# Retuning the dense-destination tally path: two more quads handled densely, six tallies a round split between the scalar and vector engines, and a repacked scratch layout

A Trainium2 kernel in raw Bass, reviewed for correctness before it was run.

## The reference

~~~python
import numpy as np
import jax
import jax.numpy as jnp
def _softmax(x, axis=-1):
    return jax.nn.softmax(x, axis=axis)
def _gelu(x):
    return jax.nn.gelu(x, approximate=True)
def _silu(x):
    return jax.nn.silu(x)
def _sigmoid(x):
    return jax.nn.sigmoid(x)
def _layernorm(x, axis=-1, eps=1e-05):
    m = jnp.mean(x, axis=axis, keepdims=True)
    v = jnp.var(x, axis=axis, keepdims=True)
    return (x - m) / jnp.sqrt(v + eps)
def _scatter_add(tgt, idx, src, axis=0):
    return tgt.at[idx].add(src)
def _segment_sum(src, seg, n):
    return jax.ops.segment_sum(src, seg, n)
kernel_name = 'mk_gnn_preln_d1_gnn_r8_ac0864'
def setup_inputs(seed: int=0):
    np.random.seed(seed)
    _w = jnp.asarray
    def _rec_inputs():
        import jax
        import jax.numpy as jnp
        _gk = jax.random.key(seed)
        x = -0.0005121 + 1.001 * jax.random.normal(jax.random.fold_in(_gk, 1), (12500, 64), jnp.float32)
        src = jax.random.randint(jax.random.fold_in(_gk, 2), (200000,), 0, 12500, jnp.int32)
        dst = jnp.minimum((12500 * jax.random.uniform(jax.random.fold_in(_gk, 3), (200000,)) ** 2.0).astype(jnp.int32), 99999)
        _o = jnp.argsort(dst, stable=True)
        src = src[_o]
        dst = dst[_o]
        return (x, src, dst)
    x, src, dst = _rec_inputs()
    def _L0_gnn_setup():
        import jax, jax.numpy as jnp
        import numpy as np
        N_NODES = 6250
        N_EDGES = 100000
        D_FEAT = 64
        D_HID = 128
        key = jax.random.key(seed)
        k_hid, k_w1, k_w2, k_src, k_dst = jax.random.split(key, 5)
        hid = jax.random.normal(k_hid, (N_NODES, D_FEAT), dtype=jnp.float32)
        W1 = jax.random.normal(k_w1, (2 * D_FEAT, D_HID), dtype=jnp.float32) * (1.0 / np.sqrt(2 * D_FEAT))
        b1 = jnp.zeros((D_HID,), dtype=jnp.float32)
        W2 = jax.random.normal(k_w2, (D_HID, D_FEAT), dtype=jnp.float32) * (1.0 / np.sqrt(D_HID))
        b2 = jnp.zeros((D_FEAT,), dtype=jnp.float32)
        src_idx = jax.random.randint(k_src, (N_EDGES,), 0, N_NODES, dtype=jnp.int64 if jax.config.jax_enable_x64 else jnp.int32)
        dst_idx = jax.random.randint(k_dst, (N_EDGES,), 0, N_NODES, dtype=jnp.int64 if jax.config.jax_enable_x64 else jnp.int32)
        return {'hid': hid, 'W1': W1, 'b1': b1, 'W2': W2, 'b2': b2, 'src_idx': src_idx, 'dst_idx': dst_idx}
    _L0_gnn_all = _L0_gnn_setup()
    _L0_gnn_in = {k: v for k, v in _L0_gnn_all.items() if k in ('W1', 'b1', 'W2', 'b2')}
    del _L0_gnn_all
    return {'x': x, 'src': src, 'dst': dst, 'L0_gnn_W1': _L0_gnn_in['W1'], 'L0_gnn_b1': _L0_gnn_in['b1'], 'L0_gnn_W2': _L0_gnn_in['W2'], 'L0_gnn_b2': _L0_gnn_in['b2']}
def reference(x, src, dst, L0_gnn_W1, L0_gnn_b1, L0_gnn_W2, L0_gnn_b2):
    import jax
    import jax.numpy as jnp
    def _L0_gnn_ref(hid, W1, b1, W2, b2, src_idx, dst_idx):
        import jax, jax.numpy as jnp
        import numpy as np
        N_NODES = 6250
        N_EDGES = 100000
        D_FEAT = 64
        D_HID = 128
        n_nodes = hid.shape[0]
        e = jnp.concatenate([hid[src_idx], hid[dst_idx]], axis=1)
        m = jax.nn.relu(e @ W1 + b1) @ W2 + b2
        s = jax.ops.segment_sum(m, dst_idx, num_segments=n_nodes)
        cnt = jax.ops.segment_sum(jnp.ones((m.shape[0],), dtype=m.dtype), dst_idx, num_segments=n_nodes)
        return s / jnp.maximum(cnt, 1.0)[:, None]
    h = jnp.maximum(_layernorm(x, axis=-1), 0.0)
    x = x + _L0_gnn_ref(h, L0_gnn_W1, L0_gnn_b1, L0_gnn_W2, L0_gnn_b2, src, dst)
    return x
_drawn_inputs = setup_inputs
def setup_inputs(seed=0):
    import zlib
    import numpy as np
    out = dict(_drawn_inputs(seed))
    spreads = {'L0_gnn_b1': (0.0, 0.1), 'L0_gnn_b2': (0.0, 0.1)}
    factors = {}
    for name, (base, spread) in spreads.items():
        noise = np.random.default_rng([zlib.crc32(name.encode()), seed]).standard_normal(out[name].shape)
        drawn = base * np.exp(spread * noise) if base else spread * noise
        out[name] = jnp.asarray(drawn.astype(out[name].dtype))
    for name, factor in factors.items():
        out[name] = (out[name] * factor).astype(out[name].dtype)
    return out
~~~

## The kernel before

This version passed the check below.

Parts that the change does not touch are left out, as marked.

~~~python
import math
from contextlib import ExitStack
import concourse.bass as bass
from concourse import mybir
F32 = mybir.dt.float32
BF16 = mybir.dt.bfloat16
I32 = mybir.dt.int32
ALU = mybir.AluOpType
U16 = mybir.dt.uint16
ACT = mybir.ActivationFunctionType
AX = mybir.AxisListType
NODES, FEAT, HID, EDGES = 12500, 64, 128, 200000
EPS = 1e-5
NP = 125
NT = NODES // NP
PAIRS = NT // 2
SPLIT = 112
UNIT = 4
UNITS = -(-PAIRS // UNIT)
LOADS = (0, 1, 3, 6, 9, UNITS)
STAGES, HS = 4, 2
WIN = 128
QE = 512
QUADS = -(-EDGES // QE)
FULL = EDGES // QE
REST = EDGES - FULL * QE
CHUNKS = -(-EDGES // 128)
QT = -(-QUADS // 128)
RAW, RAW_A = 10, 6
SLOTS, RING = 36, 26
AHEAD_LEAST, AHEAD_STEP = 8, 48
WINDOWS = 8
COUNTS = 16
Q0 = 26
COUPLES = -(-(QUADS - Q0) // 2)
GROUP_SIZES = ((126, 4), (320, 2), (QT * 128, 1))
def groups():
    first, sizes = Q0, []
    for to, size in GROUP_SIZES:
        while first < min(to, QUADS):
            sizes.append(range(first, min(first + size, QUADS)))
            first += size
    return sizes
GROUPS = groups()
GROUP = [None] * Q0 + [i for i, quads in enumerate(GROUPS) for _ in quads]
def couple(m):
    return range(Q0 + 2 * m, min(Q0 + 2 * m + 2, QUADS))
def couple_of(n):
    return (n - Q0) // 2
BLOCKS = []
for i, quads in enumerate(GROUPS):
    if quads[0] % 2:
        BLOCKS[-1].append(i)
    else:
        BLOCKS.append([i])
BLOCK = [k for m in range(COUPLES) for k, groups_k in enumerate(BLOCKS) if GROUP[Q0 + 2 * m] in groups_k]
BLOCK_END = [couple_of(GROUPS[groups_k[-1]][-1]) for groups_k in BLOCKS]
PARTS = [sorted({GROUP[n] for n in couple(m)}) for m in range(COUPLES)]
# ... lines 59 to 62 left out
FAR = 255.0
PAD = 65535
MOST = NODES // WIN + 2
ACOLS = 12800
BT = 4
BATCHES = NT // BT
LATE = 4
RISE = NODES / (EDGES / QE) ** 2
# ... lines 71 to 73 left out
    n = 0
    while RISE * max(n + 1 - LATE, 0) ** 2 < BT * NP * (b + 1) + 1:
        n += 1
    return n
MEAN_BLOCK = [min(BLOCK[couple_of(last_quad(b))] + 1, len(BLOCKS) - 1) for b in range(BATCHES)]
BEFORE, AFTER = 0.75, 1.75
def near(n):
    first = math.ceil(RISE * max(n - BEFORE, 0) ** 2 - 1 - 0.01)
    return range(max(first, 0), math.floor(RISE * (n + AFTER) ** 2 + 0.01) + 1)
DENSE = max(near(n)[-1] for n in range(Q0)) + 1
NC = 4 * Q0
HIGH_DIGITS = -(-NODES // 512)
PER_GROUP = 125 // HIGH_DIGITS
DGROUPS = -(-DENSE // PER_GROUP)
TALLIES = [(i, 4 * n + c) for i in range(DGROUPS) for n in range(Q0) for c in range(4)
           if near(n)[0] < PER_GROUP * (i + 1) and near(n)[-1] >= PER_GROUP * i]
TALLY_FIRST = [min(p for p, (i, _) in enumerate(TALLIES) if i == k) for k in range(DGROUPS)]
TALLY_LAST = [max(p for p, (i, _) in enumerate(TALLIES) if i == k) for k in range(DGROUPS)]
ROUND_TALLIES, TALLY_ROUND, TALLY_PLACES = 5, 3, 10
def tallies(m):
    first = ROUND_TALLIES * (m - TALLY_ROUND)
    return range(max(first, 0), max(min(first + ROUND_TALLIES, len(TALLIES)), 0))
def tally_round(p):
    return TALLY_ROUND + p // ROUND_TALLIES
SPAN = 1024
SPANS = -(-NODES // SPAN)
TAIL = NODES - SPAN * (SPANS - 1)
BUFFERS = 6
PRODUCT_ROUND = tally_round(len(TALLIES) - 1) + 7
SPAN_ROUNDS = [10] * (SPANS - 1) + [5]
SPAN_FIRST = [PRODUCT_ROUND + sum(SPAN_ROUNDS[:k]) for k in range(SPANS)]
PRODUCT_LAST = PRODUCT_ROUND + sum(SPAN_ROUNDS) - 1
SPREAD_FROM = PRODUCT_ROUND
MEMBER_FROM = PRODUCT_ROUND
def products_in(m):
    for k in range(SPANS):
        if 0 <= m - SPAN_FIRST[k] < SPAN_ROUNDS[k]:
            r, of = m - SPAN_FIRST[k], SPAN_ROUNDS[k]
            return [(k, d) for d in range(DENSE * r // of, DENSE * (r + 1) // of)]
    return []
def span_of(k):
    return SPAN if k < SPANS - 1 else TAIL
MEAN_AT_OF = [BLOCK_END[k] + 2 for k in MEAN_BLOCK]
MEAN_AT_OF[0] = PRODUCT_LAST + 4
while MEAN_AT_OF[0] in MEAN_AT_OF[1:]:
    MEAN_AT_OF[0] += 1
assert DENSE <= BT * NP and MEAN_AT_OF[0] < COUPLES
ORDER = sorted(range(BATCHES), key=lambda b: MEAN_AT_OF[b])
MEAN_AT = [MEAN_AT_OF[b] for b in ORDER]
assert len(set(MEAN_AT)) == BATCHES
STORED = (0, 4, 8, 12, 16, 20, 23, 24, BATCHES)
STORES = sorted((1 + max(ORDER.index(b) for b in range(first, to)), first, to) for first, to in zip(STORED, STORED[1:]))
def gnn_kernel(nc, x, src, dst, W1, b1, W2, b2, out):
    p_table = nc.dram_tensor("p_table", [NODES, HID], F32).ap()
    q_table = nc.dram_tensor("q_table", [NODES + WIN, HID], F32).ap()
    rel_table = nc.dram_tensor("rel_table", [QT * 128, QE], BF16).ap()
    tally_table = nc.dram_tensor("tally_table", [DGROUPS * PER_GROUP * HIGH_DIGITS, 512], U16).ap()
    ctx = ExitStack()
    with ctx:
        def sb(name, shape, dt=F32):
            return ctx.enter_context(nc.sbuf_tensor(name, shape, dt))
        def sem(name):
            return ctx.enter_context(nc.semaphore(name))
# ... lines 137 to 161 left out
        NE = QT * QE
        ZERO_DVE, ZERO_ACT = (2 * NE, 2 * NE + 3800), (2 * NE + 3800, 2 * NE + 6600)
# ... lines 164 to 180 left out
        src_e = sb("src_e", [128, QT * 512], I32)
        rel_e = sb("rel_e", [128, QT * 512])
        rel_q = sb("rel_q", [128, QT, QE], BF16)
        rows_of = [rel_q[:, :, :].rearrange("p t e -> p (t e)"), rows_b[:, :]]
        g = sb("g", [128, SLOTS, 4 * HID])
        slots = g[:, :, :].rearrange("p k c -> p (k c)")
        P_AT, UNIT_COLS = RAW * 512, 2 * UNIT * HID
        HT_AT = SLOTS * 512 - PAIRS * NP
        RAW_AT = HT_AT - 4 * RAW * FEAT
        HT_SLOT, RAW_SLOT = HT_AT // 512, RAW_AT // 512
        p_stage = [slots[0:NP, P_AT + k * UNIT_COLS:P_AT + (k + 1) * UNIT_COLS] for k in range(STAGES)]
        ht = slots[:, HT_AT:HT_AT + PAIRS * NP].rearrange("p (b n) -> p b n", n=NP)
        raw_h = slots[:, RAW_AT:RAW_AT + 4 * RAW * FEAT].rearrange("p (j f) -> p j f", f=FEAT)
        def above_ring(at, words, dt):
            at += RING * 512
            return slots[:, at:at + words].bitcast(dt)
        low_digits = slots[:, RING * 512:RING * 512 + 512]
        low_hot = [above_ring(512 + 256 * k, 256, BF16) for k in range(TALLY_PLACES)]
        high_hot = [above_ring(3072 + 64 * k, 64, BF16)[:, 0:125] for k in range(TALLY_PLACES)]
        tally_stage = above_ring(3712, 256, U16)[0:125, :]
        q_dense = above_ring(3712, 128, F32)[0:DENSE, :]
        tally_row = [above_ring(512 * k, 512, U16) for k in range(BUFFERS)]
        product = [above_ring(512 * k, 512, BF16) for k in range(BUFFERS)]
        p_rows = above_ring(3072, 1024, F32).rearrange("p (j h) -> p j h", h=HID)
        parts_d = norms[:, 0:SPANS * DENSE].rearrange("p (d k) -> p d k", k=SPANS)
        digit_i, digit, src_of_edge = (norms[:, NC * k:NC * (k + 1)] for k in range(3))
        high_key, low_key = (norms[:, SPANS * DENSE + NC * k:SPANS * DENSE + NC * (k + 1)] for k in range(2))
        added, by_count = (norms[:, SPANS * DENSE + DENSE * k:SPANS * DENSE + DENSE * (k + 1)] for k in range(2))
        minus_q = norms[:, 1020:1020 + DENSE]
        edges_d, of_node = norms[0:125, 1081:1081 + DGROUPS], norms[0:125, 1095:1095 + PER_GROUP]
        assert 3 * NC <= SPANS * DENSE and SPANS * DENSE + 2 * NC <= 1020 and DENSE <= min(61, NC) and DGROUPS <= 14
        work = sb("work", [128, STAGES * UNIT_COLS + 512])
        q_stage = [work[0:NP, k * UNIT_COLS:(k + 1) * UNIT_COLS] for k in range(STAGES)]
        raw_t = rows_b[:, :].bitcast(F32).rearrange("p (n k e) -> p n k e", n=2, k=4)
        spans_i = work[0:1, STAGES * UNIT_COLS:STAGES * UNIT_COLS + 512].bitcast(I32)
        w1_flat = w1[:, :, :, :].rearrange("p a b h -> p (a b h)")
        qw = [(work if k < 4 else w1_flat)[:, HID * (k % 4):HID * (k % 4 + 1)] for k in range(WINDOWS)]
        member = work[:, 512:2560].rearrange("p (k c w) -> p k c w", k=2, c=8)
        spreads = [work[:, 2560 + 1024 * k:2560 + 1024 * (k + 1)] for k in range(2)]
        windows_of = member[0:1, 1, 0:4, :].rearrange("o c w -> o (c w)").bitcast(I32)
        z_all = [ctx.enter_context(nc.psum_tensor(f"z{i}", [128, 1024], F32)) for i in range(2)]
        single = [ctx.enter_context(nc.psum_tensor(f"bank{i}", [128, 512], F32))[:, :] for i in (2, 3, 6, 7)]
        halves = [z[:, 512 * k:512 * (k + 1)] for z in z_all for k in range(2)]
        bank = halves[0:2] + single[0:2] + halves[2:4] + single[2:4]
        u_bank, turn_bank = bank[2:4], bank[4]
        o = bank[7][0:NP, WIN:WIN + BT * (FEAT + 1)].rearrange("p (t f) -> p t f", t=BT)
        v_bank = bank[6][0:FEAT + 1, 0:2 * WIN]
        columns_p = bank[7][:, 0:WIN]
        z, turned = z_all
# ... lines 230 to 321 left out
        def first_rows_in(eng):
            eng.wait_ge(raw_p_done, RAW)
            for k in range(RAW // 2, RING // 2):
                eng.wait_ge(gathered[k], 128)
        def items(eng, per_quad, per_window, after=None):
            count_items = eng.alloc_register("items")
            eng.reg_mov(count_items, 1)
# ... lines 329 to 340 left out
        def _(sp):
# ... lines 342 to 350 left out
            sp.dma_start(idx_raw[:, :].rearrange("p (n c) -> p n c", c=4),
                         src[Q0 * QE:(Q0 + RAW) * QE].rearrange("(n p c) -> p n c", p=128, c=4)).then_inc(idx_in, 16)
            for n, (u, to) in enumerate(zip(LOADS, LOADS[1:])):
                b = slice(UNIT * u, min(UNIT * to, PAIRS))
# ... lines 355 to 395 left out
            def store_tallies(i):
                sp.wait_ge(tally_staged, i + 1)
                at = i * PER_GROUP * HIGH_DIGITS
                sp.dma_start(tally_table[at:at + PER_GROUP * HIGH_DIGITS, :], tally_stage).then_inc(tally_out, 16)
            def load_p_rows(k):
                if k == 0:
                    sp.wait_ge(tally_out, 16 * DGROUPS)
                else:
                    sp.wait_ge(turned_done, k)
# ... lines 405 to 419 left out
            def dense(m):
                if m == TALLY_ROUND - 3:
                    sp.dma_start(q_dense, q_table[0:DENSE, :]).then_inc(q_dense_in, 16)
                for i in range(DGROUPS):
                    if m == tally_round(TALLY_LAST[i]) + 6:
# ... lines 425 to 514 left out
        def _(act):
# ... lines 516 to 530 left out
            def root_of(n, rows, to):
                act.wait_ge(m2_done, n + 1)
                nc.scalar.activation(to, to, ACT.Sqrt, bias=eps[0:rows, :], scale=1.0 / FEAT).then_inc(std_done, 1)
            def load_root(n):
                s = slice(2 * UNIT * LOADS[n], min(2 * UNIT * LOADS[n + 1], NT))
# ... lines 536 to 583 left out
            def spread_of(m):
# ... lines 585 to 588 left out
                nc.scalar.activation(spreads[m % 2][:, 0:w], rows_of[m // 2 % 2][:, at:at + w], ACT.Abs,
                                     bias=rows_f[:, :], scale=-1.0).then_inc(far_done, 1)
                act.wait_ge(far_done, fars_to(m) + 1)
                at = 0
# ... lines 593 to 599 left out
            def members_of(m):
                act.wait_ge(u_psum, m - 1)
                for c in range(8):
                    last = nc.scalar.activation(member[:, m % 2, c, :], columns[:, :], ACT.Abs,
                                                bias=rel_e[:, NC + 8 * m + c:NC + 8 * m + c + 1], scale=-1.0)
                last.then_inc(far_done, 1)
                act.wait_ge(far_done, fars_to(m + 1))
                to = member[:, m % 2, :, :]
                nc.scalar.activation(to, to, ACT.Relu, bias=1.0, scale=-1.0)
            def relu(m):
                act.wait_ge(z_done, m + 1)
                nc.scalar.activation(rows_of_p(m), z[:, 0:HID * chunks_in(m)], ACT.Relu).then_inc(r_done, 1)
            def copy_sums(k):
                w = WIN * len(BLOCKS[k])
                act.wait_ge(u_psum, BLOCK_END[k] + 1)
                nc.scalar.copy(sums_u[:, k % 2, 0:w], u_bank[k % 2][:, 0:w]).then_inc(u_copied, 1)
            def far_low_of(p):
                if p >= TALLY_PLACES:
                    act.wait_ge(tallied, p - TALLY_PLACES + 1)
                j = TALLIES[p][1]
                nc.scalar.activation(low_hot[p % TALLY_PLACES], low_digits, ACT.Abs, bias=low_key[:, j:j + 1], scale=1.0)\
                    .then_inc(far_low_done, 1)
            def low_hot_of(p):
                act.wait_ge(far_low_done, p + 1)
                nc.scalar.activation(low_hot[p % TALLY_PLACES], low_hot[p % TALLY_PLACES], ACT.Relu, bias=1.0, scale=-1.0)\
                    .then_inc(low_hot_done, 1)
            def stage_tallies(i):
                act.wait_ge(tally_psum, i + 1)
                if i:
                    act.wait_ge(tally_out, 16 * i)
                nc.scalar.activation(tally_stage, tally_bank[i % 2][0:125, :], ACT.Copy,
                                     accum_out=edges_d[:, i:i + 1]).then_inc(tally_staged, 1)
            def dense(m):
                if m == TALLY_ROUND:
                    act.wait_ge(edge_keys, 10)
                    act.wait_ge(q_dense_psum, 1)
                for i in range(DGROUPS):
                    if m == tally_round(TALLY_LAST[i]) + 2:
                        stage_tallies(i)
                of = tallies(m)
                for p in of[0:1]:
                    far_low_of(p)
                for p in of:
                    if p + 1 in of:
                        far_low_of(p + 1)
                    low_hot_of(p)
            def fast():
                act.wait_ge(dst_table, QT)
                for m in range(COUPLES + 1):
                    if SPREAD_FROM <= m + 1 < COUPLES:
                        spread_of(m + 1)
                    if m < COUPLES:
                        relu(m)
                    if m >= 1 and m - 1 == BLOCK_END[BLOCK[m - 1]]:
                        copy_sums(BLOCK[m - 1])
                    if MEMBER_FROM <= m + 1 < COUPLES:
                        members_of(m + 1)
                    dense(m)
            def general():
                first_rows_in(act)
                def window_general(n, j, m):
                    act.wait_ge(m_turned, m)
                    nc.scalar.copy(spreads[0][:, 0:QE], turn_bank[:, :]).then_inc(m_spread, 1)
# ... lines 663 to 669 left out
        def _(dve):
# ... lines 671 to 678 left out
            def squares_of(n, st, a_two, a_diff, a_var):
                dve.wait_ge(stats_done, n + 1)
                nc.vector.tensor_tensor(a_two, st[:, :, 1], st[:, :, 4], ALU.add).then_inc(two_done, 1)
                nc.vector.tensor_tensor(a_diff, st[:, :, 1], st[:, :, 4], ALU.subtract).then_inc(diff_done, 1)
                nc.vector.tensor_tensor(a_var, st[:, :, 2], st[:, :, 5], ALU.add).then_inc(var_done, 1)
                dve.wait_ge(diff_done, n + 1)
                nc.vector.scalar_tensor_tensor(a_diff, a_diff, 16.0, a_diff, ALU.mult, ALU.mult).then_inc(sq_done, 1)
                dve.wait_ge(var_done, n + 1)
                dve.wait_ge(sq_done, n + 1)
                nc.vector.tensor_tensor(a_var, a_var, a_diff, ALU.add).then_inc(m2_done, 1)
            def scales_of(n, a_two, a_std, a_rstd, a_shift):
                dve.wait_ge(std_done, n + 1)
                nc.vector.reciprocal(a_rstd, a_std).then_inc(rstd_done, 1)
                dve.wait_ge(rstd_done, n + 1)
                dve.wait_ge(two_done, n + 1)
                nc.vector.scalar_tensor_tensor(a_shift, a_two, -0.5, a_rstd, ALU.mult, ALU.mult).then_inc(shift_done, 1)
            def load_tiles(n):
                return slice(2 * UNIT * LOADS[n], min(2 * UNIT * LOADS[n + 1], NT))
# ... lines 697 to 727 left out
            def raw_scales(n, at, to):
# ... lines 729 to 736 left out
                nc.vector.tensor_tensor(rows, rows, r_rstd[:, s].unsqueeze(2).to_broadcast([128, 4 * (to - at), FEAT]),
                                        ALU.mult).then_inc(raw_scaled, 1)
                dve.wait_ge(raw_scaled, 1 + (at > 0))
                dve.wait_ge(shift_done, n + 1)
                nc.vector.tensor_tensor(rows, rows, r_shift[:, s].unsqueeze(2).to_broadcast([128, 4 * (to - at), FEAT]),
                                        ALU.add).then_inc(raw_h_done, 1)
            def q_of(u):
                dve.wait_ge(q_psum, u + 1)
                if u >= STAGES:
                    dve.wait_ge(q_out[u % STAGES], 32 * (u // STAGES))
                for m in range(banks_of(u)):
                    nc.vector.tensor_tensor(q_stage[u % STAGES][:, 512 * m:512 * (m + 1)]
                                            .rearrange("p (t h) -> p t h", h=HID),
                                            rows_bank[(UNITS + u) % 2][m][0:NP, :].rearrange("p (t h) -> p t h", h=HID),
                                            b1_all[:, :].unsqueeze(1).to_broadcast([NP, 4, HID]),
                                            ALU.add).then_inc(q_staged, 1)
            raw_scales(len(LOADS) - 1, 0, RAW_A)
            nc.vector.tensor_copy(src_f[:, 1:QT, :], src_i[:, 1:QT, :]).then_inc(src_cast, 1)
# ... lines 755 to 761 left out
            dve.wait_ge(dst_cast, 1)
            nc.vector.tensor_reduce(low[:, :], dst_f[:, :, :], AX.X, ALU.min).then_inc(low_done, 1)
            nc.vector.tensor_reduce(high[:, 0:QT - 1], dst_f[:, 0:QT - 1, :], AX.X, ALU.max).then_inc(high_done, 1)
            nc.vector.scalar_tensor_tensor(real[:, :], dst_f[:, QT - 1, :], float(PAD), dst_f[:, QT - 1, :],
                                           ALU.is_lt, ALU.mult).then_inc(real_done, 1)
            dve.wait_ge(real_done, 1)
            nc.vector.tensor_reduce(high[:, QT - 1:QT], real[:, :], AX.X, ALU.max).then_inc(high_done, 1)
            dve.wait_ge(consts, 3)
            for t in range(QT):
                nc.vector.tensor_scalar(limit[:, t:t + 1], rows_f[:, :], float(128 * t - LATE), 0.0,
                                        ALU.add, ALU.max).then_inc(limit_done, 1)
            dve.wait_ge(limit_done, QT)
            nc.vector.scalar_tensor_tensor(limit[:, :], limit[:, :], RISE, limit[:, :],
                                           ALU.mult, ALU.mult).then_inc(limit_done, 1)
            dve.wait_ge(low_done, 1)
            dve.wait_ge(limit_done, QT + 1)
# ... lines 778 to 780 left out
            first = Q0
            nc.vector.memset(base[:, 0:Q0], 0.0).then_inc(base_done, 1)
            for k, (to, size) in enumerate(GROUP_SIZES):
                shape = [128, (to - first) // size, size]
# ... lines 785 to 789 left out
                first = to
            dve.wait_ge(base_done, 1 + len(GROUP_SIZES))
            for t in range(QT):
                nc.vector.scalar_tensor_tensor(diagonal[:, t, :], base[:, 128 * t:128 * (t + 1)], 1.0, ident[:, :],
                                               ALU.mult, ALU.mult, accum_out=low_group[:, t:t + 1]).then_inc(group_done, 1)
            dve.wait_ge(group_done, QT)
            nc.vector.tensor_tensor(span[:, :], high[:, :], low_group[:, :], ALU.subtract).then_inc(span_done, 1)
            dve.wait_ge(span_done, 1)
            dve.wait_ge(early_done, 1)
            nc.vector.scalar_tensor_tensor(worst[:, :], early[:, :], float(WIN), span[:, :],
                                           ALU.mult, ALU.add).then_inc(worst_done, 1)
            edge, below, above = limit[0:Q0, 0:1], early[0:Q0, 0:1], early[0:Q0, 1:2]
            dve.wait_ge(worst_done, 1)
            nc.vector.tensor_scalar(edge, rows_f[0:Q0, :], -BEFORE, 0.0, ALU.add, ALU.max).then_inc(dense_range, 1)
            dve.wait_ge(dense_range, 1)
            nc.vector.scalar_tensor_tensor(edge, edge, RISE, edge, ALU.mult, ALU.mult).then_inc(dense_range, 1)
            dve.wait_ge(dense_range, 2)
            nc.vector.scalar_tensor_tensor(below, low[0:Q0, 0:1], 1.0, edge, ALU.add, ALU.is_lt).then_inc(dense_range, 1)
            dve.wait_ge(dense_range, 3)
            nc.vector.tensor_scalar(edge, rows_f[0:Q0, :], AFTER, 0.0, ALU.add, ALU.max).then_inc(dense_range, 1)
            dve.wait_ge(dense_range, 4)
            nc.vector.scalar_tensor_tensor(edge, edge, RISE, edge, ALU.mult, ALU.mult).then_inc(dense_range, 1)
            dve.wait_ge(dense_range, 5)
            nc.vector.tensor_tensor(above, edge, high[0:Q0, 0:1], ALU.is_lt).then_inc(dense_range, 1)
            dve.wait_ge(dense_range, 6)
            nc.vector.tensor_tensor(below, below, above, ALU.add).then_inc(dense_range, 1)
            dve.wait_ge(dense_range, 7)
            nc.vector.scalar_tensor_tensor(worst[0:Q0, 0:1], below, float(WIN), worst[0:Q0, 0:1],
                                           ALU.mult, ALU.add).then_inc(worst_done, 1)
            for t in range(QT):
                nc.vector.tensor_scalar(rel_q[:, t, :].rearrange("q (c e) -> q c e", c=4), edges_of(dst_f, t),
                                        low_group[:, t:t + 1], FAR, ALU.subtract, ALU.min).then_inc(row_table, 1)
            dve.wait_ge(span_psum, 2)
            nc.vector.tensor_copy(worst_i[:, :], bank[2][0:1, :]).then_inc(worst_done_i, 1)
# ... lines 824 to 827 left out
            for t in range(QT):
                dve.wait_ge(dst_psum, t + 1)
                w = base[:, 128 * t:128 * (t + 1)].rearrange("e (o q) -> e o q", o=1)
                nc.vector.tensor_tensor(columns_of(rel_e, t), tile_of(bank[t % 2]), w.to_broadcast([128, 4, 128]),
                                        ALU.subtract).then_inc(dst_table, 1)
            dve.wait_ge(src_table, QT)
            nc.vector.tensor_copy(columns_p, columns[:, :]).then_inc(columns_done, 1)
            for k in range(STAGES):
                dve.wait_ge(q_out[k], all_out(k))
            def spread_of(m):
# ... lines 838 to 841 left out
                for k, i in enumerate(PARTS[m]):
# ... lines 843 to 845 left out
                    nc.vector.tensor_scalar(spreads[m % 2][:, at:at + w], rows_of[m // 2 % 2][:, row:row + w], rows_f[:, :],
                                            0.0, ALU.is_equal, ALU.add, accum_out=count[:, j:j + 1]).then_inc(spread_done, 1)
                    at += w
            def members_of(m):
                if m >= 2:
                    dve.wait_ge(u_psum, m - 1)
                nc.vector.tensor_tensor(member[:, m % 2, :, :],
                                        columns_p.unsqueeze(1).to_broadcast([128, 8, WIN]),
                                        rel_e[:, NC + 8 * m:NC + 8 * m + 8].unsqueeze(2).to_broadcast([128, 8, WIN]),
                                        ALU.is_equal).then_inc(m_made, 1)
            def add_sums(k, firsts):
                dve.wait_ge(v_psum, k + 1)
                for j, i in enumerate(BLOCKS[k]):
                    if j:
                        dve.wait_ge(v_done, groups_to(k) + j)
                    v = sums[:, bass.ds(firsts[(GROUPS[i][0] - Q0) % 8], WIN)]
                    nc.vector.tensor_tensor(v, v, v_bank[:, WIN * j:WIN * (j + 1)], ALU.add).then_inc(v_done, 1)
            def means(i):
                b, k = ORDER[i], i % 2
                dve.wait_ge(o_psum, i + 1)
                if i >= 2:
                    dve.wait_ge(mean_done, i - 1)
                nc.vector.tensor_scalar(most[:, k, :], o[:, :, FEAT], 1.0, None, ALU.max).then_inc(most_done, 1)
                dve.wait_ge(most_done, i + 1)
                nc.vector.reciprocal(inverse[:, k, :], most[:, k, :]).then_inc(inverse_done, 1)
                dve.wait_ge(inverse_done, i + 1)
                for j in range(BT):
                    t = BT * b + j
                    last = nc.vector.scalar_tensor_tensor(xs[:, t, :], o[:, j, 0:FEAT], inverse[:, k, j:j + 1],
                                                          xs[:, t, :], ALU.mult, ALU.add)
                last.then_inc(mean_done, 1)
            def edge_keys_of():
                nc.vector.tensor_scalar(digit_i.bitcast(I32), src_e[:, 0:NC], 9, None, ALU.arith_shift_right)\
                    .then_inc(edge_keys, 1)
                dve.wait_ge(edge_keys, 1)
                nc.vector.tensor_copy(digit, digit_i.bitcast(I32)).then_inc(edge_keys, 1)
                nc.vector.tensor_copy(src_of_edge, src_e[:, 0:NC]).then_inc(edge_keys, 1)
                dve.wait_ge(edge_keys, 3)
                nc.vector.scalar_tensor_tensor(high_key, rel_e[:, 0:NC], float(HIGH_DIGITS), digit, ALU.mult, ALU.add)\
                    .then_inc(edge_keys, 1)
                nc.vector.scalar_tensor_tensor(low_key, digit, 512.0, src_of_edge, ALU.mult, ALU.subtract)\
                    .then_inc(edge_keys, 1)
                for k in range(4):
                    nc.vector.tensor_scalar(low_digits[:, 128 * k:128 * (k + 1)], columns[:, :], float(128 * k), None, ALU.add)\
                        .then_inc(edge_keys, 1)
                nc.vector.tensor_reduce(of_node, ident[0:125, 0:125].rearrange("p (j a) -> p j a", a=HIGH_DIGITS), AX.X, ALU.add)\
                    .then_inc(edge_keys, 1)
            def high_hot_of(p):
                if p == 0:
                    dve.wait_ge(edge_keys, 5)
                if p >= TALLY_PLACES:
                    dve.wait_ge(tallied, p - TALLY_PLACES + 1)
                i, j = TALLIES[p]
                nc.vector.tensor_scalar(high_hot[p % TALLY_PLACES], columns_p[:, 0:125], high_key[:, j:j + 1],
                                        float(-PER_GROUP * HIGH_DIGITS * i), ALU.subtract, ALU.is_equal).then_inc(high_hot_done, 1)
            def product_of(i, k, d):
                dve.wait_ge(tally_in[i % BUFFERS], 16 * (i // BUFFERS + 1))
                dve.wait_ge(turned_done, k + 1)
                w = span_of(k)
                nc.vector.scalar_tensor_tensor(product[i % BUFFERS][:, 0:w], turned[:, 0:w], minus_q[:, d:d + 1],
                                               tally_row[i % BUFFERS][:, 0:w], ALU.max, ALU.mult,
                                               accum_out=parts_d[:, d, k:k + 1]).then_inc(product_done, 1)
            def dense(m):
                if m == TALLY_ROUND - 2:
                    edge_keys_of()
                if m == TALLY_ROUND:
                    dve.wait_ge(q_dense_psum, 1)
                    nc.vector.tensor_scalar(minus_q, tally_bank[1][:, 0:DENSE], -1.0, None, ALU.mult).then_inc(minus_q_done, 1)
                    dve.wait_ge(minus_q_done, 1)
                for k, d in products_in(m):
                    product_of(DENSE * k + d, k, d)
                if m == PRODUCT_LAST + 1:
                    dve.wait_ge(product_done, SPANS * DENSE)
                    nc.vector.tensor_reduce(added, parts_d, AX.X, ALU.add).then_inc(added_done, 1)
                    dve.wait_ge(edges_psum, 1)
                    nc.vector.tensor_tensor(by_count, minus_q, tally_bank[0][:, 0:DENSE], ALU.mult).then_inc(added_done, 1)
                    dve.wait_ge(added_done, 2)
                    nc.vector.tensor_tensor(by_count, added, by_count, ALU.subtract).then_inc(added_done, 1)
                if m == PRODUCT_LAST + 2:
                    dve.wait_ge(v_dense_psum, 1)
# ... lines 926 to 954 left out
            def general():
# ... lines 956 to 966 left out
                def window_general(n, j, m):
# ... lines 968 to 976 left out
                    dve.wait_ge(m_spread, m)
                    nc.vector.tensor_reduce(count[:, 0:1], spreads[0][:, 0:QE], AX.X, ALU.add).then_inc(counted, 1)
                    dve.wait_ge(q_spread, m)
                    dve.wait_ge(rows_in, gathers)
                    nc.vector.tensor_tensor(g[:, 1, :], bank[0][:, :], g[:, 0, :], ALU.add).then_inc(z_made, 1)
                    dve.wait_ge(v_made, m)
                    nc.vector.tensor_tensor(v, v, v_bank[:, 0:WIN], ALU.add).then_inc(item_done, 1)
                def quad_done(n):
                    dve.sem_inc(rows_used, 1)
                dve.wait_ge(item_done, items(dve, None, window_general, quad_done))
                dve.sem_inc(all_added, 1)
                for i in range(BATCHES):
# ... lines 989 to 991 left out
        def _(pe):
# ... lines 993 to 1025 left out
            def products_q(u):
                pe.wait_ge(p_staged, banks_to(min(UNITS, UNITS - 1 + u)))
                if u >= 2:
                    pe.wait_ge(q_staged, banks_to(u - 1))
# ... lines 1030 to 1079 left out
            pe.wait_ge(dst_cast, 1)
            pe.wait_ge(base_done, 1 + len(GROUP_SIZES))
            turn_edges(dst_f, 0, bank[0], dst_psum)
            pe.wait_ge(span_done_i, 1)
# ... lines 1084 to 1105 left out
            def add_rows(m):
                if 2 * m < RAW:
                    pe.wait_ge(raw_p_done, 2 * m + 2)
                else:
                    pe.wait_ge(gathered[slot(Q0 + 2 * m) // 2], rows_landed(m))
                for n in couple(m):
                    w = HID * chunks_of(n)
# ... lines 1113 to 1132 left out
            def times_w2(k):
                if k:
                    pe.wait_ge(v_done, groups_to(k))
                for j, i in enumerate(BLOCKS[k]):
                    parts = [parts_to(m) + p for m in range(COUPLES) for p, of in enumerate(PARTS[m]) if of == i]
                    turn_counts(parts, WIN * j)
                w = WIN * len(BLOCKS[k])
                pe.wait_ge(u_copied, k + 1)
                nc.tensor.matmul(v_bank[0:FEAT, 0:w], w2[:, :], sums_u[:, k % 2, 0:w],
                                 start=True, stop=True).then_inc(v_psum, 1)
            def turn_sums(i):
                b = ORDER[i]
                if i:
                    pe.wait_ge(mean_done, i)
                for j in range(BT):
                    t = BT * b + j
                    first = 2 * NP * (t // 2) + t % 2
                    last = nc.tensor.matmul(o[:, j, :], sums[:, first:first + 2 * NP - 1:2], fold[:, :],
                                            start=True, stop=True)
                last.then_inc(o_psum, 1)
            def tally(p):
                i, j = TALLIES[p]
                pe.wait_ge(high_hot_done, p + 1)
                pe.wait_ge(low_hot_done, p + 1)
                if p == TALLY_FIRST[i]:
                    if i >= 2:
                        pe.wait_ge(tally_staged, i - 1)
                    else:
                        pe.wait_ge(minus_q_done, 1)
                last = nc.tensor.matmul(tally_bank[i % 2][0:125, :], high_hot[p % TALLY_PLACES], low_hot[p % TALLY_PLACES],
                                        start=p == TALLY_FIRST[i], stop=p == TALLY_LAST[i])
                last.then_inc(tallied, 1)
                if p == TALLY_LAST[i]:
                    pe.wait_ge(tallied, p + 1)
                    pe.sem_inc(tally_psum, 1)
            def turn_p(k):
                pe.wait_ge(p_rows_in, 16 * (k + 1) if k < SPANS - 1 else 16 * (k + 2))
                if k:
                    pe.wait_ge(product_done, DENSE * k)
                else:
                    pe.wait_ge(tally_staged, DGROUPS)
                for j in range(-(-span_of(k) // 128)):
                    rows = min(128, span_of(k) - 128 * j)
                    last = nc.tensor.transpose(turned[:, 128 * j:128 * j + rows], p_rows[0:rows, j, :], ident[0:rows, 0:rows])
                last.then_inc(turned_done, 1)
            def dense(m):
                if m == TALLY_ROUND - 1:
                    pe.wait_ge(q_dense_in, 16)
                    nc.tensor.transpose(tally_bank[1][:, 0:DENSE], q_dense, ident[0:DENSE, 0:DENSE]).then_inc(q_dense_psum, 1)
                for p in tallies(m - 1):
                    tally(p)
# ... lines 1184 to 1186 left out
                if m == PRODUCT_LAST:
                    pe.wait_ge(product_done, SPANS * DENSE)
                    pe.wait_ge(edge_keys, 10)
                    for i in range(DGROUPS):
# ... lines 1191 to 1248 left out
_INS = ["x", "src", "dst", "L0_gnn_W1", "L0_gnn_b1", "L0_gnn_W2", "L0_gnn_b2"]
def kernel(**inputs):
# ... lines 1251 to 1256 left out
    for name in _INS:
        a = _np.ascontiguousarray(inputs[name])
        arrays[f"in_{name}_dram"] = a
        args.append(nc.dram_tensor(f"in_{name}_dram", a.shape, _mybir.dt.from_np(a.dtype), kind="ExternalInput").ap())
    out = nc.dram_tensor("out_0_dram", [NODES, FEAT], F32, kind="ExternalOutput").ap()
# ... lines 1262 to 1265 left out
~~~

## The change

The change moves the boundary between the dense head of the edge list and the windowed remainder from quad 26 to quad 28, so the windowed loop loses one couple. It raises the tally rate from five to six per round with twelve one-hot places. Two of every six low-digit one-hots are built on the vector engine with a single `is_equal`, and the other four stay on the scalar engine as Abs then Relu. Keys, counts and partial sums are repacked into `norms` and the area above the ring, so that 68 dense nodes and 14 tally groups fit.

~~~diff
--- before.py
+++ after.py
@@ -30,11 +30,11 @@
 SLOTS, RING = 36, 26
 AHEAD_LEAST, AHEAD_STEP = 8, 48
 WINDOWS = 8
 COUNTS = 16
-Q0 = 26
+Q0 = 28
 COUPLES = -(-(QUADS - Q0) // 2)
-GROUP_SIZES = ((126, 4), (320, 2), (QT * 128, 1))
+GROUP_SIZES = ((128, 4), (320, 2), (QT * 128, 1))
 def groups():
     first, sizes = Q0, []
     for to, size in GROUP_SIZES:
         while first < min(to, QUADS):
@@ -88,9 +88,10 @@
 TALLIES = [(i, 4 * n + c) for i in range(DGROUPS) for n in range(Q0) for c in range(4)
            if near(n)[0] < PER_GROUP * (i + 1) and near(n)[-1] >= PER_GROUP * i]
 TALLY_FIRST = [min(p for p, (i, _) in enumerate(TALLIES) if i == k) for k in range(DGROUPS)]
 TALLY_LAST = [max(p for p, (i, _) in enumerate(TALLIES) if i == k) for k in range(DGROUPS)]
-ROUND_TALLIES, TALLY_ROUND, TALLY_PLACES = 5, 3, 10
+ROUND_TALLIES, TALLY_ROUND, TALLY_PLACES = 6, 3, 12
+VECTOR_TALLIES = (1, 4)
 def tallies(m):
     first = ROUND_TALLIES * (m - TALLY_ROUND)
     return range(max(first, 0), max(min(first + ROUND_TALLIES, len(TALLIES)), 0))
 def tally_round(p):
@@ -99,13 +100,17 @@
 SPANS = -(-NODES // SPAN)
 TAIL = NODES - SPAN * (SPANS - 1)
 BUFFERS = 6
 PRODUCT_ROUND = tally_round(len(TALLIES) - 1) + 7
-SPAN_ROUNDS = [10] * (SPANS - 1) + [5]
+SPAN_ROUNDS = [10] * (SPANS - 1) + [6]
 SPAN_FIRST = [PRODUCT_ROUND + sum(SPAN_ROUNDS[:k]) for k in range(SPANS)]
 PRODUCT_LAST = PRODUCT_ROUND + sum(SPAN_ROUNDS) - 1
 SPREAD_FROM = PRODUCT_ROUND
 MEMBER_FROM = PRODUCT_ROUND
+def on_vector(p):
+    return p % ROUND_TALLIES in VECTOR_TALLIES
+def on_scalar_to(p):
+    return sum(not on_vector(k) for k in range(p))
 def products_in(m):
     for k in range(SPANS):
         if 0 <= m - SPAN_FIRST[k] < SPAN_ROUNDS[k]:
             r, of = m - SPAN_FIRST[k], SPAN_ROUNDS[k]
@@ -195,21 +200,21 @@
             at += RING * 512
             return slots[:, at:at + words].bitcast(dt)
         low_digits = slots[:, RING * 512:RING * 512 + 512]
         low_hot = [above_ring(512 + 256 * k, 256, BF16) for k in range(TALLY_PLACES)]
-        high_hot = [above_ring(3072 + 64 * k, 64, BF16)[:, 0:125] for k in range(TALLY_PLACES)]
-        tally_stage = above_ring(3712, 256, U16)[0:125, :]
-        q_dense = above_ring(3712, 128, F32)[0:DENSE, :]
+        high_hot = [above_ring(3584 + 64 * k, 64, BF16)[:, 0:125] for k in range(TALLY_PLACES)]
+        tally_stage = above_ring(4352, 256, U16)[0:125, :]
+        q_dense = above_ring(4352, 128, F32)[0:DENSE, :]
         tally_row = [above_ring(512 * k, 512, U16) for k in range(BUFFERS)]
         product = [above_ring(512 * k, 512, BF16) for k in range(BUFFERS)]
         p_rows = above_ring(3072, 1024, F32).rearrange("p (j h) -> p j h", h=HID)
         parts_d = norms[:, 0:SPANS * DENSE].rearrange("p (d k) -> p d k", k=SPANS)
         digit_i, digit, src_of_edge = (norms[:, NC * k:NC * (k + 1)] for k in range(3))
-        high_key, low_key = (norms[:, SPANS * DENSE + NC * k:SPANS * DENSE + NC * (k + 1)] for k in range(2))
-        added, by_count = (norms[:, SPANS * DENSE + DENSE * k:SPANS * DENSE + DENSE * (k + 1)] for k in range(2))
-        minus_q = norms[:, 1020:1020 + DENSE]
-        edges_d, of_node = norms[0:125, 1081:1081 + DGROUPS], norms[0:125, 1095:1095 + PER_GROUP]
-        assert 3 * NC <= SPANS * DENSE and SPANS * DENSE + 2 * NC <= 1020 and DENSE <= min(61, NC) and DGROUPS <= 14
+        high_key, low_key = (norms[:, NC * k:NC * (k + 1)] for k in (3, 4))
+        minus_q, added = (norms[:, SPANS * DENSE + DENSE * k:SPANS * DENSE + DENSE * (k + 1)] for k in range(2))
+        by_count, low_seen = minus_q, norms[:, 1090:1091]
+        edges_d, of_node = norms[0:125, 1060:1060 + DGROUPS], norms[0:125, 1080:1080 + PER_GROUP]
+        assert 5 * NC <= SPANS * DENSE and (SPANS + 2) * DENSE <= 1060 and DENSE <= NC and DGROUPS <= 20
         work = sb("work", [128, STAGES * UNIT_COLS + 512])
         q_stage = [work[0:NP, k * UNIT_COLS:(k + 1) * UNIT_COLS] for k in range(STAGES)]
         raw_t = rows_b[:, :].bitcast(F32).rearrange("p (n k e) -> p n k e", n=2, k=4)
         spans_i = work[0:1, STAGES * UNIT_COLS:STAGES * UNIT_COLS + 512].bitcast(I32)
@@ -616,12 +621,12 @@
             def far_low_of(p):
                 if p >= TALLY_PLACES:
                     act.wait_ge(tallied, p - TALLY_PLACES + 1)
                 j = TALLIES[p][1]
-                nc.scalar.activation(low_hot[p % TALLY_PLACES], low_digits, ACT.Abs, bias=low_key[:, j:j + 1], scale=1.0)\
+                nc.scalar.activation(low_hot[p % TALLY_PLACES], low_digits, ACT.Abs, bias=low_key[:, j:j + 1], scale=-1.0)\
                     .then_inc(far_low_done, 1)
             def low_hot_of(p):
-                act.wait_ge(far_low_done, p + 1)
+                act.wait_ge(far_low_done, on_scalar_to(p + 1))
                 nc.scalar.activation(low_hot[p % TALLY_PLACES], low_hot[p % TALLY_PLACES], ACT.Relu, bias=1.0, scale=-1.0)\
                     .then_inc(low_hot_done, 1)
             def stage_tallies(i):
                 act.wait_ge(tally_psum, i + 1)
@@ -635,14 +640,14 @@
                     act.wait_ge(q_dense_psum, 1)
                 for i in range(DGROUPS):
                     if m == tally_round(TALLY_LAST[i]) + 2:
                         stage_tallies(i)
-                of = tallies(m)
+                of = [p for p in tallies(m) if not on_vector(p)]
                 for p in of[0:1]:
                     far_low_of(p)
-                for p in of:
-                    if p + 1 in of:
-                        far_low_of(p + 1)
+                for p, after in zip(of, of[1:] + [None]):
+                    if after:
+                        far_low_of(after)
                     low_hot_of(p)
             def fast():
                 act.wait_ge(dst_table, QT)
                 for m in range(COUPLES + 1):
@@ -882,9 +887,9 @@
                 nc.vector.tensor_copy(src_of_edge, src_e[:, 0:NC]).then_inc(edge_keys, 1)
                 dve.wait_ge(edge_keys, 3)
                 nc.vector.scalar_tensor_tensor(high_key, rel_e[:, 0:NC], float(HIGH_DIGITS), digit, ALU.mult, ALU.add)\
                     .then_inc(edge_keys, 1)
-                nc.vector.scalar_tensor_tensor(low_key, digit, 512.0, src_of_edge, ALU.mult, ALU.subtract)\
+                nc.vector.scalar_tensor_tensor(low_key, digit, -512.0, src_of_edge, ALU.mult, ALU.add)\
                     .then_inc(edge_keys, 1)
                 for k in range(4):
                     nc.vector.tensor_scalar(low_digits[:, 128 * k:128 * (k + 1)], columns[:, :], float(128 * k), None, ALU.add)\
                         .then_inc(edge_keys, 1)
@@ -895,8 +900,11 @@
                     dve.wait_ge(edge_keys, 5)
                 if p >= TALLY_PLACES:
                     dve.wait_ge(tallied, p - TALLY_PLACES + 1)
                 i, j = TALLIES[p]
+                if on_vector(p):
+                    nc.vector.tensor_scalar(low_hot[p % TALLY_PLACES], low_digits, low_key[:, j:j + 1], 0.0,
+                                            ALU.is_equal, ALU.add, accum_out=low_seen)
                 nc.vector.tensor_scalar(high_hot[p % TALLY_PLACES], columns_p[:, 0:125], high_key[:, j:j + 1],
                                         float(-PER_GROUP * HIGH_DIGITS * i), ALU.subtract, ALU.is_equal).then_inc(high_hot_done, 1)
             def product_of(i, k, d):
                 dve.wait_ge(tally_in[i % BUFFERS], 16 * (i // BUFFERS + 1))
@@ -1152,9 +1160,10 @@
                 last.then_inc(o_psum, 1)
             def tally(p):
                 i, j = TALLIES[p]
                 pe.wait_ge(high_hot_done, p + 1)
-                pe.wait_ge(low_hot_done, p + 1)
+                if not on_vector(p):
+                    pe.wait_ge(low_hot_done, on_scalar_to(p + 1))
                 if p == TALLY_FIRST[i]:
                     if i >= 2:
                         pe.wait_ge(tally_staged, i - 1)
                     else:
~~~

## The check

The check is the build for the chip, then a run in the instruction-level simulator with its race detector on. The run must end, and the outputs must be finite and agree with the reference within bounds. The ways it can end:

A. it passes
B. a data race: two accesses to the same memory (SBUF, PSUM or DRAM) that nothing orders, a PSUM bank conflict among them
C. a semaphore race: a wait that different increments can meet, or an increment or clear that is not ordered with a wait and can change what the wait sees
D. deadlock or hang: instructions wait on each other for ever, whether the build finds the cycle, the simulator stops, or the run times out
E. NaN or inf turns up in an output or on the way
F. wrong values: finite, but they differ from the reference by more than the check allows
G. a read of memory that was never written or still holds another tile's data, or an access out of bounds
H. the build refuses the kernel: no space, an operand or instruction that the hardware rules do not allow, or a check of the builder such as low-precision accumulation
I. the chip stops the program with an error

## The review, before the run

Constants. `Q0`=28 gives `COUPLES`=182, `DENSE`=68, `NC`=112, `DGROUPS`=14 and 236 tallies in 40 rounds. `PRODUCT_ROUND` is 49 and `PRODUCT_LAST` is 174. (128-28)/4=25 groups divides evenly. `Q0` stays even, so couples and blocks keep their alignment.

Means. Batch 0 starts at 178, collides with batch 22 and moves to 179, below 182. `ORDER` is unchanged, so the `o_psum` and `mean_done` counts hold.

Layout above the ring (5120 words). `low_hot` takes 512..3584, `high_hot` 3584..4352 and `tally_stage` 4352..4608. `p_rows` and `tally_row` reuse the one-hot area. `load_p_rows(0)` waits `tally_out` 16*14, which follows every tally. Safe.

`norms`. `parts_d` is 0..884, and the keys at 336..560 now lie inside it. The first product waits `turned_done`. `turn_p(0)` waits `tally_staged, DGROUPS`, and each stage follows the tallies, which follow both key readers. `minus_q` 884..952, `added` 952..1020, `edges_d` 1060..1074, `of_node` 1080..1085 and `low_seen` 1090 are disjoint. `by_count = minus_q` is overwritten only after `product_done, SPANS * DENSE`. Safe.

Semaphores. ACT handles offsets 0, 2, 3, 5 of each six. `far_low_done` and `low_hot_done` rise once per scalar tally, and both waits use `on_scalar_to(p + 1)`. Twelve places are two rounds, so a place always belongs to the same engine. Both writers wait `tallied, p - TALLY_PLACES + 1`. For a vector tally, PE waits only `high_hot_done`. The low one-hot is the preceding DVE instruction, and later-instruction completion already covers earlier ones in `means` (`last.then_inc`). Safe.

Numerics. `low_key` is now src mod 512. `Abs(key - digit)` and `is_equal` give the same one-hot, exact in bf16. The `accum_out` form with a bf16 output and an fp32 accumulator is already used in `product_of`.

Same-engine hazards. `low_digits` is written by DVE under `edge_keys` 6..9, yet `high_hot_of(0)` waits only 5. The page "VectorE: DVE Perf Modes" says an unsynchronised same-engine read after write can be stale. At `TALLY_ROUND`, `dve.wait_ge(minus_q_done, 1)` waits for a later DVE instruction and therefore covers it, provided the hidden call follows that block in the round.

`low_seen` is written by every vector tally with no increment and no wait between p=1 and p=4. Nobody reads it and DVE is in order, so the value is harmless. A detector that wants a semaphore between two writes of one engine would object. Elsewhere the kernel is careful: `means` double-buffers `most`, and `edge` is rewritten only after `dense_range, 3`. This place deserves the least trust.

Deadlock. The last groups have 12, 8 and 4 tallies, and `tally_round(TALLY_LAST)` is 40, 41, 42. Tally 232 opens group 13 in PE round 42 and waits `tally_staged, 12`, which ACT produces in its round 42. The earlier version had one round of slack there. ACT first needs `z_done` for couple 42 and `u_psum` for couple 41. This is live if PE calls `dense(m)` after that work, as ACT does. `stage_tallies(12)` and `(13)` need SP three rounds ahead, a lead the old last pair (44, 45) also needed.

PE's wait at `PRODUCT_LAST` now shares round 174 with a mean. That is live if `turn_sums` precedes `dense`.

Product buffers. In the ten-round spans up to 7 products a round now use 6 buffers. The old last span already ran up to 12 a round, so the load protocol copes.

Engine switch. `SPREAD_FROM` becomes 49, odd, so couples 48 and 49 of one row buffer are read by different engines. The row-reload wait is hidden.

Chances: A 47, B 30, C 3, D 11, E 1, F 3, G 2, H 2, I 1.

Forecast: A

## The result

The version failed with a data race.

~~~text
RaceCondition: Single-core race (core 0)
READ(g) without proper synchronization with prior op WRITE(g) which is DVE instruction #383, but this READ is only synchronized with DVE instructions through #382.
Prior Instruction I-17895 : DVE TensorScalarPtr out=[dt.float32@g_set+13312:[[18432, 128], [1, 128]]] in=[dt.float32@columns_set:[[128, 128], [1, 128]], 0] op0=AluOpType.add reverse0=False op1=AluOpType.bypass reverse1=False apply_transpose=False is_tensor_scalar_addr=False is_scalar_tensor_tensor=False is_tensor_tensor_scan=False negate_second_output=False  update:S[edge_keys]++1
Current Instruction I-17929 : DVE TensorScalarPtr out=[dt.bfloat16@g_set+28160:[[36864, 128], [1, 512]], dt.float32@norms_set+1090:[[1100, 128], [1, 1]]] in=[dt.float32@g_set+13312:[[18432, 128], [1, 512]], dt.float32@norms_set+449:[[1100, 128], [1, 1]], 0] op0=AluOpType.is_equal reverse0=False op1=AluOpType.add reverse1=False apply_transpose=False is_tensor_scalar_addr=False is_scalar_tensor_tensor=False is_tensor_tensor_scan=False negate_second_output=False 
~~~

## The repair

A later version passed the same check. Against the failing version:

~~~diff
--- before.py
+++ after.py
@@ -205,21 +205,21 @@
         tally_stage = above_ring(4352, 256, U16)[0:125, :]
         q_dense = above_ring(4352, 128, F32)[0:DENSE, :]
         tally_row = [above_ring(512 * k, 512, U16) for k in range(BUFFERS)]
         product = [above_ring(512 * k, 512, BF16) for k in range(BUFFERS)]
         p_rows = above_ring(3072, 1024, F32).rearrange("p (j h) -> p j h", h=HID)
         parts_d = norms[:, 0:SPANS * DENSE].rearrange("p (d k) -> p d k", k=SPANS)
         digit_i, digit, src_of_edge = (norms[:, NC * k:NC * (k + 1)] for k in range(3))
         high_key, low_key = (norms[:, NC * k:NC * (k + 1)] for k in (3, 4))
         minus_q, added = (norms[:, SPANS * DENSE + DENSE * k:SPANS * DENSE + DENSE * (k + 1)] for k in range(2))
-        by_count, low_seen = minus_q, norms[:, 1090:1091]
+        by_count, low_seen = minus_q, norms[:, 1086:1086 + TALLY_PLACES]
         edges_d, of_node = norms[0:125, 1060:1060 + DGROUPS], norms[0:125, 1080:1080 + PER_GROUP]
-        assert 5 * NC <= SPANS * DENSE and (SPANS + 2) * DENSE <= 1060 and DENSE <= NC and DGROUPS <= 20
+        assert 5 * NC <= SPANS * DENSE and (SPANS + 2) * DENSE <= 1060 and DENSE <= NC and DGROUPS <= 20 and TALLY_PLACES <= 14
         work = sb("work", [128, STAGES * UNIT_COLS + 512])
         q_stage = [work[0:NP, k * UNIT_COLS:(k + 1) * UNIT_COLS] for k in range(STAGES)]
         raw_t = rows_b[:, :].bitcast(F32).rearrange("p (n k e) -> p n k e", n=2, k=4)
         spans_i = work[0:1, STAGES * UNIT_COLS:STAGES * UNIT_COLS + 512].bitcast(I32)
         w1_flat = w1[:, :, :, :].rearrange("p a b h -> p (a b h)")
         qw = [(work if k < 4 else w1_flat)[:, HID * (k % 4):HID * (k % 4 + 1)] for k in range(WINDOWS)]
         member = work[:, 512:2560].rearrange("p (k c w) -> p k c w", k=2, c=8)
         spreads = [work[:, 2560 + 1024 * k:2560 + 1024 * (k + 1)] for k in range(2)]
         windows_of = member[0:1, 1, 0:4, :].rearrange("o c w -> o (c w)").bitcast(I32)
@@ -891,25 +891,25 @@
                 nc.vector.scalar_tensor_tensor(low_key, digit, -512.0, src_of_edge, ALU.mult, ALU.add)\
                     .then_inc(edge_keys, 1)
                 for k in range(4):
                     nc.vector.tensor_scalar(low_digits[:, 128 * k:128 * (k + 1)], columns[:, :], float(128 * k), None, ALU.add)\
                         .then_inc(edge_keys, 1)
                 nc.vector.tensor_reduce(of_node, ident[0:125, 0:125].rearrange("p (j a) -> p j a", a=HIGH_DIGITS), AX.X, ALU.add)\
                     .then_inc(edge_keys, 1)
             def high_hot_of(p):
                 if p == 0:
-                    dve.wait_ge(edge_keys, 5)
+                    dve.wait_ge(edge_keys, 10)
                 if p >= TALLY_PLACES:
                     dve.wait_ge(tallied, p - TALLY_PLACES + 1)
                 i, j = TALLIES[p]
                 if on_vector(p):
                     nc.vector.tensor_scalar(low_hot[p % TALLY_PLACES], low_digits, low_key[:, j:j + 1], 0.0,
-                                            ALU.is_equal, ALU.add, accum_out=low_seen)
+                                            ALU.is_equal, ALU.add, accum_out=low_seen[:, p % TALLY_PLACES:p % TALLY_PLACES + 1])
                 nc.vector.tensor_scalar(high_hot[p % TALLY_PLACES], columns_p[:, 0:125], high_key[:, j:j + 1],
                                         float(-PER_GROUP * HIGH_DIGITS * i), ALU.subtract, ALU.is_equal).then_inc(high_hot_done, 1)
             def product_of(i, k, d):
                 dve.wait_ge(tally_in[i % BUFFERS], 16 * (i // BUFFERS + 1))
                 dve.wait_ge(turned_done, k + 1)
                 w = span_of(k)
                 nc.vector.scalar_tensor_tensor(product[i % BUFFERS][:, 0:w], turned[:, 0:w], minus_q[:, d:d + 1],
                                                tally_row[i % BUFFERS][:, 0:w], ALU.max, ALU.mult,
                                                accum_out=parts_d[:, d, k:k + 1]).then_inc(product_done, 1)
~~~

## Which parts matter

Each of these was run through the same check:

- only the part of the repair at lines 214 to 216 (from `by_count, low_seen = minus_q, norms[:, 1090:1091]`) of the failing version: was refused by the build ("AssertionError: tensor_scalar accum_out must be a scalar (free_size=1), got 12 /   line 998, in _: if_one_window(dve, fast, general) /   line 321, in if_one_window: fast()")
- only the part of the repair at lines 900 to 900 (from `dve.wait_ge(edge_keys, 5)`) of the failing version: failed with a data race ("RaceCondition: Single-core race (core 0) / WRITE(norms) without proper synchronization with prior op WRITE(norms) which is DVE instruction #393, but this WRITE is only synchronized with DVE instructions through #387. / Prior Instruction I-17929 : DVE TensorScalarPtr out=[dt.bfloat16@g_set+28160:[[36864, 128], [1, 512]], dt.float32@norms_set+1090:[[1100, 128], [1, 1]]] in=[dt.float32@g_set+13312:[[18432, 128], [1, 512]], dt.float32@norms_set+449:[[1100, 128], [1, 1]], 0] op0=AluOpType.is_equal reverse0=False op1=AluOpType.add reverse1=False apply_transpos")
- only the part of the repair at lines 906 to 906 (from `ALU.is_equal, ALU.add, accum_out=low_seen)`) of the failing version: was refused by the build ("IndexError: slice (Some(1), Some(2), None) for dimension 1 is out of range [0, 1] for [128, 1] /   line 998, in _: if_one_window(dve, fast, general) /   line 321, in if_one_window: fast()")
- the repair without its part at lines 214 to 216 (from `by_count, low_seen = minus_q, norms[:, 1090:1091]`) of the failing version: was refused by the build ("IndexError: slice (Some(1), Some(2), None) for dimension 1 is out of range [0, 1] for [128, 1] /   line 998, in _: if_one_window(dve, fast, general) /   line 321, in if_one_window: fast()")
- the repair without its part at lines 900 to 900 (from `dve.wait_ge(edge_keys, 5)`) of the failing version: failed with a data race, as before
- the repair without its part at lines 906 to 906 (from `ALU.is_equal, ALU.add, accum_out=low_seen)`) of the failing version: was refused by the build ("AssertionError: tensor_scalar accum_out must be a scalar (free_size=1), got 12 /   line 998, in _: if_one_window(dve, fast, general) /   line 321, in if_one_window: fast()")

## Why

The change gives the vector engine a new reader of `low_digits` but leaves the wait in front of it as it was. There are two kinds of unordered pair on that engine. The tool reported the first.

**First pair: `low_digits`.** The increments of `edge_keys` in `edge_keys_of` run as follows:
- 1 is `digit_i`, 2 `digit`, 3 `src_of_edge`, 4 `high_key`, 5 `low_key`.
- 6 to 9 are the four `tensor_scalar` writes of `low_digits`.
- 10 is `of_node`.

In the earlier version DVE read only `high_key` among these in `high_hot_of`, so `dve.wait_ge(edge_keys, 5)` was enough. `low_digits` was read by ACT, after `act.wait_ge(edge_keys, 10)`.

The change adds `tensor_scalar(low_hot[...], low_digits, low_key[...], ..., accum_out=low_seen)` on DVE behind the wait of 5.

The message fits exactly. `g_set+13312` is `RING * 512` = 26 * 512, the start of `low_digits`. The 128 columns written are the k = 0 slice, increment 6, instruction #383. "Synchronized through #382" is increment 5, `low_key`.

The reader takes `norms_set+449`. `low_key` starts at 4 * 112 = 448, so j = 1. It writes bf16 element 28160, word 14080 = 13312 + 512 + 256, which is `low_hot[1]`. This is tally 1, the first for which `on_vector` holds.

**Second pair: `low_seen`.** Every vector tally writes the same word, `norms[:, 1090:1091]`. Those writes carry no increment of their own, and below p = 12 `high_hot_of` has no `tallied` wait. With only the wait repaired, the tool reports WRITE(norms) against instruction #393. That is tally 1 again, at `norms_set+1090`, synchronized only through #387, which is increment 10. The printed message stops before the later instruction. By the code the next writer of that word is tally 4.

**The repair.** Each pair has its own cure, and both are needed:
- `dve.wait_ge(edge_keys, 10)` orders tally 1 and all later ones after the four writes. Without it, the version fails as before.
- `low_seen` becomes `TALLY_PLACES` columns, and `accum_out` takes column `p % TALLY_PLACES`. Tallies 1 and 4 then write different words. A column comes back after twelve tallies, behind `dve.wait_ge(tallied, p - TALLY_PLACES + 1)`. PE reaches that count only after `high_hot_done` for the older tally, which DVE raises after the older `low_seen` write.

The declaration and the slice belong together. Either one alone is refused by the build, so those refusals say nothing about the race. The clause `TALLY_PLACES <= 14` only guards 1086 + 14 = 1100 columns and orders nothing.

Both cures put real order, or separate storage, where there was none. The rest of the change (`Q0` = 28, the repacked `norms`, the engine split) stays in the version that passed.

**Not settled.** The call of `high_hot_of` is in lines left out. `minus_q` is written in `dense(3)`, after `edge_keys_of` in `dense(1)`, so its number is above #387. Both reports stop at #387 or below, so neither flagged access had `dve.wait_ge(minus_q_done, 1)` before it. A wait of 9 in place of 10, or a form without `accum_out`, was not run.

## On a chip

Harm on a chip looks unlikely on this path but is not excluded. "VectorE: DVE Perf Modes" reports stale same-engine reads between consecutive operations with no semaphore, cured by one intervening DVE operation, and here `of_node` and tally 0's `high_hot` stand between the last `low_digits` write and the reader; that is a measurement, not a guarantee. No printed line reads `low_seen`, so the order of its writes changes no value there.

## The review in hindsight

The review found both pairs and argued each away.

On the first it wrote that `dve.wait_ge(minus_q_done, 1)` "covers it, provided the hidden call follows that block in the round". The proviso was never established, so the suspicion was not closed by any line. The printed code gave no order beyond `edge_keys` 5. It also held a comparison: ACT, the existing reader of `low_digits`, waits `edge_keys, 10`, while the new DVE reader inherited a wait of 5, which ends at `low_key`. The placement of the call is in lines left out and could not be read.

On `low_seen` it wrote "Nobody reads it and DVE is in order, so the value is harmless". That argues about values, whereas the check asks for order. The next sentence says a detector would object, and the run with only the wait repaired shows that it does. With two open pairs under a race detector, B should have outweighed A.

It also gave `low_seen` the least trust, although the `low_digits` read comes first. The checks of layout, ACT counts and the place cycle agree with the repaired version, which keeps them apart from the columns of `low_seen`.

## What to carry to other kernels

When work moves to another engine, list every operand the new instruction reads and compare each with the count in the wait before it; an old wait was set for the old instruction's operands and may not cover those of the new one. Program order on the vector engine does not count as order for the race detector, for a read after a write or for two writes. An `accum_out` target that nobody reads is still a write, so check what orders each write of a column with the next write of the same column.
